# A change to a kernel

A Trainium2 kernel in raw Bass. Each change is traced through the code before it is run; then its result is given, and at the end why.

## The kernel

This version passes the check below. Parts that the changes do not touch are left out, as marked.

~~~python
from contextlib import ExitStack
import numpy as np
import concourse.bass as bass
from concourse import mybir
F32 = mybir.dt.float32
I32 = mybir.dt.int32
BF16 = mybir.dt.bfloat16
ALU = mybir.AluOpType
ACT = mybir.ActivationFunctionType
AX = mybir.AxisListType
P = 128
DEPTH = 4
TPG = 4
# ... lines 14 to 16 left out
        self.eng, self.sem, self.n, self.i, self.per = eng, sem, 0, None, 0
    def value(self):
        return self.n if self.i is None else self.i * self.per + (self.n - self.start * self.per)
    def link(self, ins):
        ins.then_inc(self.sem, 1)
        self.n += 1
        self.eng.wait_ge(self.sem, self.value())
    def enter(self, i, per, start=0):
        self.i, self.per, self.at, self.start = i, per, self.n, start
# ... lines 26 to 28 left out
def build(nc, a, out):
    N, D = a["x"].shape
    E = a["src"].shape[0]
    NT = -(-N // P)
    LAST = N - (NT - 1) * P
    EP = next(p for p in range(P, 0, -1) if E % p == 0)
    EC = E // EP
    H, _, O = a["L0_gnn_Ws"].shape
    R = a["L1_gnn_rel_emb"].shape[0]
    NE, _, FH = a["L0_ffn_w1"].shape
# ... lines 39 to 43 left out
    A0 = D + H
# ... lines 45 to 47 left out
    CH = 5
    NCH = NT // CH
    SELECTED = max(1, N // 2) - 1
# ... lines 51 to 58 left out
    def sb(name, shape, dt=F32, c=ctx):
        return c.enter_context(nc.sbuf_tensor(name, shape, dt))
# ... lines 61 to 63 left out
    def sem(name):
        phase_sems.append(nc.alloc_semaphore(name=name))
        return phase_sems[-1]
# ... lines 67 to 78 left out
    own = [sb(f"own{l}", [P, NT, h, 3], BF16) for l, h in enumerate((H, 1))]
    own_f = [sb(f"own_f{l}", [P, 2, NT, h]) for l, h in enumerate((H, 1))]
    iota = sb("iota", [P, R])
    ones = sb("ones", [P, P])
    before = sb("before", [P, P])
# ... lines 84 to 136 left out
    class Dense:
# ... lines 138 to 170 left out
        def scalar_std(self, act, i, t0, n):
# ... lines 172 to 174 left out
            nc.scalar.activation(var, var, ACT.Sqrt, bias=eps[:, :], scale=1.0 / D).then_inc(self.std, 1)
# ... lines 176 to 185 left out
        def scaled(self, act, at):
# ... lines 187 to 190 left out
            nc.scalar.activation(self.xn[:, r, :], X[:, bass.ds(t, 1), :].rearrange("p a d -> p (a d)"), ACT.Identity,
                                 bias=norm_of[:, 1, bass.ds(t, 1)], scale=norm_of[:, 3, bass.ds(t, 1)])\
# ... lines 193 to 236 left out
    class Sort:
        def __init__(self, tag, c, rows, cols, buckets, unit, units, oh=None, run=None, psum=None):
# ... lines 239 to 246 left out
            self.totals, self.sums = sem(tag + "_totals"), sem(tag + "_sums")
        def tensor(self, pe):
            pe.wait_ge(self.totals, 1)
# ... lines 250 to 252 left out
        def vector(self, dve, link, bucket, tile_of_unit, where, parts, placed):
            B, rows, cols, v = self.B, self.rows, self.cols, nc.vector
            oh, run, s, si = self.oh, self.run, self.small, self.smalli
            full = [rows, B, cols]
# ... lines 257 to 263 left out
            v.tensor_tensor(self.tot[:, :], run[:, :, cols - 1], s[0:rows, 5, :], ALU.subtract)\
                .then_inc(self.totals, 1)
# ... lines 266 to 292 left out
    CB = 25
    NBLK = EC // CB
    NB = NT + 1
    CK = 8
    PIECE = 4096
    COLS = 4 * CK
    ROWS = -(-(EP * CB + NT * 2 * (CK - 1)) // COLS)
    SROWS = ROWS + -ROWS % 16
    KC = COLS // CK
# ... lines 302 to 306 left out
    ST = [g * TPG for g in GROUPS]
    UNITS_L = [s // u for s, u in zip(ST, TPUS)]
    FIELDS = (2, 2)
    KINDS = (1, 2)
    assert max(ST) <= TILES
    NUM = 10 * NBLK * NB + NBLK * KC * NB
    ones_b = sb("ones_b", [P, P], BF16)
    before_b = sb("before_b", [P, P], BF16)
    quad = sb("quad", [P, KC])
# ... lines 316 to 318 left out
    rec_d = [[dram(f"records{l}_{i}", (CHUNKS + NBLK * SROWS * KC, CK * FIELDS[l]), F32) for i in range(COPIES[l])]
# ... lines 320 to 326 left out
    relcol = sb("relcol", [P, 2, 3], BF16)
    relcol_f = sb("relcol_f", [P, 2, 2])
    def span(flat, at, n, *shape):
# ... lines 330 to 335 stand in the diff
            self.hot, self.run = (m[0:EP, :].rearrange("p (k b c) -> p k b c", k=NBLK, b=NB) for m in (hot, run))
# ... lines 337 to 342 stand in the diff
            self.pos = sb(tag + "pos", [EP, 3, EC], I32, c=c)
            self.chunk = sb(tag + "chunk", [P, NBLK, KC], I32, c=c)
            self.small = sb(tag + "small", [P, 6, NB], c=c)
            self.smalli = sb(tag + "smalli", [P, 2, NB], I32, c=c)
            self.chunkf = sb(tag + "chunkf", [P, NBLK, KC], c=c)
            self.unitf = sb(tag + "unitf", [P, 4], c=c)
        def count_signals(self):
            tag = f"s{self.l}_"
            self.totals, self.counted = sem(tag + "totals"), sem(tag + "counted")
# ... lines 352 to 355 left out
        def keep_moves(self):
            tag = f"s{self.l}_"
            self.marked, self.put, self.kept, self.landed, self.merged, self.turned = (
                sem(tag + n) for n in ("marked", "put", "kept", "landed", "merged", "turned"))
# ... lines 360 to 364 left out
            link(v.tensor_copy(keyb[:, :], keyi[:, :]))
        def mark_buckets(self, link, keyb):
            v = nc.vector
# ... lines 368 to 388 stand in the diff
            v.tensor_copy(self.tot[:, :, 0:1], end[:, :, 0:1])
            return v.tensor_tensor(self.tot[:, :, 1:], end[:, :, 1:], end[:, :, 0:NB - 1], ALU.subtract)
        def count(self, pe, total, earlier):
            flat = self.tot[:, :, :].rearrange("p k b -> p (k b)")
# ... lines 393 to 398 stand in the diff
                parts = [work[:, j * nn:(j + 1) * nn] for j in range(10)]
                at = 10 * nn
            else:
# ... lines 402 to 410 stand in the diff
                return m.rearrange("p (b k) -> p b k", k=NBLK)
            return flat, numi, within, by_block, by_bucket
        def starts(self, link, work, total, earlier):
            v = nc.vector
            nn = NBLK * NB
            flat, numi, within, by_block, by_bucket = self.views(work)
            size, run, start = (by_block(flat[j]) for j in range(3))
            ahead = by_bucket(flat[7])
            link(v.tensor_copy(by_bucket(flat[4]), by_block(total[:, 0:nn]).rearrange("p k b -> p b k")))
            link(v.tensor_tensor_scan(flat[5], flat[4], flat[4], 0.0, ALU.add, ALU.max))
            link(v.tensor_tensor(flat[6], flat[5], flat[4], ALU.subtract))
            link(v.tensor_tensor(ahead, by_bucket(flat[6]),
                                 by_bucket(flat[6])[:, :, 0:1].to_broadcast([P, NB, NBLK]), ALU.subtract))
# ... lines 424 to 429 left out
            link(v.tensor_tensor(by_block(flat[0]).rearrange("p k b -> p b k"), by_bucket(flat[5]), by_bucket(flat[6]),
                                 ALU.subtract))
            link(v.tensor_tensor_scan(flat[1], flat[0], flat[0], 0.0, ALU.add, ALU.max))
            link(v.tensor_tensor(flat[2], flat[1], flat[0], ALU.subtract))
            link(v.tensor_tensor(start[:, 1:, :], start[:, 1:, :],
                                 run[:, 0:NBLK - 1, NB - 1:NB].to_broadcast([P, NBLK - 1, NB]), ALU.subtract))
            link(v.scalar_tensor_tensor(by_block(flat[3]).rearrange("p k b -> p b k"), by_bucket(flat[6]), -float(CK),
                                        ahead, ALU.mult, ALU.add))
            base = self.base[:, :, :]
# ... lines 439 to 445 stand in the diff
            s, si = self.small, self.smalli
            per = self.tpu * P // CK
            link(v.tensor_scalar(si[:, 0, :], by_bucket(flat[5])[:, :, NBLK - 1], float(per - 1), None, ALU.add))
# ... lines 449 to 451 left out
            link(v.tensor_tensor(s[:, 4, :], s[:, 3, :], s[:, 2, :], ALU.subtract))
            link(v.tensor_scalar(s[:, 5, :], s[:, 4, :], float(per), None, ALU.mult))
        def chunks(self, link, work):
            v, s = nc.vector, self.small
            flat, numi, within, by_block, by_bucket = self.views(work)
            start = by_block(flat[2])
            moved = by_bucket(flat[6])
            link(v.tensor_tensor(moved, moved, s[:, 5, :].unsqueeze(2).to_broadcast([P, NB, NBLK]), ALU.add))
            delta, step = by_block(flat[7]), by_block(flat[5])
            link(v.tensor_tensor(delta, moved.rearrange("p b k -> p k b"), start, ALU.subtract))
            link(v.tensor_copy(delta[:, :, NT], dump[:, :]))
            link(v.tensor_copy(flat[5], flat[7]))
            link(v.tensor_tensor(step[:, :, 1:], delta[:, :, 1:], delta[:, :, 0:NT], ALU.subtract))
            full = [P, NBLK, KC, NB]
            link(v.tensor_tensor(within, quad[:, :].unsqueeze(1).unsqueeze(3).to_broadcast(full),
                                 start.unsqueeze(2).to_broadcast(full), ALU.is_ge))
            link(v.tensor_tensor(within, within, step.unsqueeze(2).to_broadcast(full), ALU.mult))
            link(v.tensor_reduce(self.chunkf[:, :, :], within, AX.X, ALU.add))
            v.tensor_tensor(self.chunk[:, :, :], self.chunkf[:, :, :],
                            quad[:, :].unsqueeze(1).to_broadcast([P, NBLK, KC]), ALU.add).then_inc(self.addressed, 1)
        def unit_starts(self, link, work):
# ... lines 473 to 475 left out
            begun = self.views(work)[0][7][:, 0:nu * NT].rearrange("p (u b) -> p u b", b=NT)
# ... lines 477 to 479 left out
            v.tensor_scalar(self.unitf[:, 0:nu], self.unitf[:, 0:nu], -1.0, None, ALU.add).then_inc(self.unit_ready, 1)
        def select(self, link, k, n, chosen, hot=None):
            v = nc.vector
# ... lines 483 to 488 stand in the diff
                link(v.tensor_tensor(picked, picked, self.hot[:, blocks, :, :], ALU.mult))
            else:
                runs = self.flat_run[0:EP, k * NB * CB:(k + 1) * NB * CB]
                steps = hot.rearrange("p b c -> p (b c)")
                v.tensor_copy(steps[:, 0:1], runs[:, 0:1])
                link(v.tensor_tensor(steps[:, 1:], runs[:, 1:], runs[:, 0:NB * CB - 1], ALU.subtract))
                link(v.tensor_tensor(picked, picked, hot.unsqueeze(1), ALU.mult))
            link(v.tensor_reduce(self.pos[:, 0, at].rearrange("p (k c) -> p k c", c=CB),
                                 picked.rearrange("p k b c -> p k c b"), AX.X, ALU.max))
# ... lines 498 to 503 stand in the diff
            link(v.tensor_copy(numi, self.field[:, :, 0]))
            for j, part in enumerate((-PIECE, (PIECE - 1) & ~63, 63)):
                link(v.tensor_scalar(places, numi, part, None, ALU.bitwise_and))
                link(v.tensor_copy(planes[:, :, j], places))
            link(v.tensor_copy(planes[:, :, 3], self.field[:, :, 1]))
            self.planes = planes
        def mark(self, dve, link, k, rows, cols, moved):
            v = nc.vector
            at = slice(k * CB, (k + 1) * CB)
# ... lines 513 to 521 stand in the diff
                return
            full = [EP, CB, COLS]
            if k >= 1:
                dve.wait_ge(self.marked, k)
            link(v.tensor_tensor(cols[:, :, :], self.pos[:, 2, at].unsqueeze(2).to_broadcast(full),
                                 iota[0:EP, 0:COLS].unsqueeze(1).to_broadcast(full), ALU.is_equal))
            source = self.field if self.planes is None else self.planes
            full = [EP, CB, source.shape[2], COLS]
            v.tensor_tensor(moved[:, k % bufs, :, :, :], cols[:, :, :].unsqueeze(2).to_broadcast(full),
                            source[:, at, :].unsqueeze(3).to_broadcast(full), ALU.mult).then_inc(self.marked, 1)
        def mark_parts(self, link, k, cols, moved, number):
            v = nc.vector
            half = cols.shape[1]
            for lo in range(0, CB, half):
                n = min(half, CB - lo)
                at = slice(k * CB + lo, k * CB + lo + n)
                full = [EP, n, COLS]
                link(v.tensor_tensor(cols[:, 0:n, :], self.pos[:, 2, at].unsqueeze(2).to_broadcast(full),
                                     number[0:EP, 0:COLS].unsqueeze(1).to_broadcast(full), ALU.is_equal))
                full = [EP, n, self.planes.shape[2], COLS]
                ins = v.tensor_tensor(moved[:, 0, lo:lo + n, :, :], cols[:, 0:n, :].unsqueeze(2).to_broadcast(full),
                                      self.planes[:, at, :].unsqueeze(3).to_broadcast(full), ALU.mult)
# ... lines 544 to 553 stand in the diff
                                moved[:, k % bufs, c, :, :].rearrange("p f c -> p (f c)"),
                                start=(c == 0), stop=(c == CB - 1))
            ins.then_inc(self.put, 1)
        def keep(self, act, k, psum, ordered):
            act.wait_ge(self.put, k + 1)
            nc.scalar.activation(ordered[0:ROWS, k, :, :],
                                 psum[0:ROWS, 0:self.nf * COLS].rearrange("p (f c) -> p c f", f=self.nf),
                                 ACT.Copy).then_inc(self.kept, 1)
        def keep_planes(self, dve, k, psum, ordered):
            v = nc.vector
            dve.wait_ge(self.put, k + 1)
            plane = psum[0:ROWS, 0:4 * COLS].rearrange("p (f c) -> p c f", f=4)
            v.tensor_reduce(ordered[0:ROWS, k, :, 0], plane[:, :, 0:3], AX.X, ALU.add)
            v.tensor_copy(ordered[0:ROWS, k, :, 1], plane[:, :, 3]).then_inc(self.kept, 1)
        def scatter(self, pool, k, ordered, some=range(4)):
            n = COPIES[self.l]
            if some[0] == 0:
                pool.wait_ge(self.kept, k + 1)
                if k >= n:
                    pool.wait_ge(self.scattered[k % n], 16 * KC * (k // n))
            for j in some:
# ... lines 575 to 578 left out
        def load(self, sp, copies):
            n = COPIES[self.l]
            for i, lines in enumerate(copies):
                sp.wait_ge(self.scattered[i], 16 * KC * -(-(NBLK - i) // n))
# ... lines 583 to 592 left out
        def turn(self, pe, lines, banks):
            self.whole(pe)
            pe.wait_ge(self.kept, NBLK)
# ... lines 596 to 626 left out
        def turn_units(self, pe, psum):
            pe.wait_ge(self.unit_ready, 1)
            for j in range(4 // self.tpu):
                ins = pe.matmul(psum[:, j * P:(j + 1) * P], self.unitf[:, j:j + 1].to_broadcast([P, P]), ident[:, :],
                                start=True, stop=True)
            ins.then_inc(self.unit_turned, 1)
        def keep_units(self, dve, psum):
            dve.wait_ge(self.unit_turned, 1)
            n = 512 // self.tpu
            nc.vector.tensor_copy(unit_tile[self.l][:, :], psum[:, 0:n]).then_inc(self.unit_kept, 1)
    segi = sb("segi", [P, max(ST)], I32)
    c1 = ctx.enter_context(ExitStack())
    hot_run = sb("hot_run", [P, 2, NBLK * NB * CB], BF16, c=c1)
    flat_hot, flat_run = hot_run[:, 0, :], hot_run[:, 1, :]
    es1 = EdgeSort(1, flat_hot, flat_run, sb("field1", [EP, EC, FIELDS[1]], c=c1),
                   sb("tot1", [EP, NBLK, NB], BF16, c=c1))
    keyb1 = sb("keyb1", [EP, EC], BF16, c=c1)
    with ExitStack() as c:
        raw = sb("raw", [EP, 3, EC], I32, c=c)
        elem = sb("elem", [EP, EC], c=c)
        psS = ps("sort_ps", [P, 3, 512], c)
        es = EdgeSort(0, flat_hot, flat_run, sb("field0", [EP, EC, FIELDS[0]], c=c),
                      sb("tot0", [EP, NBLK, NB], BF16, c=c))
        es.keep_places(c)
# ... lines 651 to 661 stand in the diff
        chosen = sb("chosen", [EP, 2, NB, CB], c=c)
        ordered = sb("ordered0", [P, NBLK, COLS, FIELDS[0]], c=c)
        lines = sb("lines0", [P, TILES // P, P * FIELDS[0]], c=c)
        lines_b = span(work, 0, P, TILES // P, P * FIELDS[0])
# ... lines 666 to 672 stand in the diff
        sources = sem("sources_loaded")
        chain = sem("chain1")
        dn = Dense("ln0", c, W0)
        wcat = sb("wcat", [P, KD, W0], c=c)
# ... lines 677 to 683 stand in the diff
            def _(sp):
                flat = "(p c) -> p c"
                sp.dma_start(raw[:, 0, :], a["src"].rearrange(flat, p=EP)).then_inc(sources, 16)
                sp.dma_start(raw[:, 1, :], a["dst"].rearrange(flat, p=EP)).then_inc(loaded, 16)
                sp.dma_start(elem[:, :], a["edge_weight"].rearrange(flat, p=EP)).then_inc(loaded, 16)
# ... lines 689 to 706 left out
                def store(s, dyn):
                    t, q, r = dn.locate(s, dyn, 0)
                    sp.wait_ge(fready, t + 1)
                    sp.dma_start(table0[bass.ds(t * P, P), :], frow[:, r, :]).then_inc(fstored[r], 16)
# ... lines 711 to 715 left out
            def _(pool):
                g = nc.gpsimd
                g.memset(ones_b[:, :], 1.0).then_inc(consts, 1)
                g.memset(ident[:, :], 0.0).then_inc(consts, 1)
                g.memset(before[:, :], 1.0).then_inc(consts, 1)
                g.memset(ones[:, :], 1.0).then_inc(consts, 1)
# ... lines 722 to 736 left out
                g.affine_select(out=padrow[:, NT - 1:NT], in_=padrow[:, NT - 1:NT], compare_op=ALU.is_gt, fill=1.0,
                                base=LAST, pattern=[[0, 1]], channel_multiplier=-1).then_inc(consts, 1)
                pool.wait_ge(consts, 13)
                g.tensor_copy(before_b[:, :], before[:, :]).then_inc(consts, 1)
                g.tensor_copy(ident_b[:, :], ident[:, :]).then_inc(consts, 1)
                g.tensor_copy(iota_b[:, :], iota[:, :]).then_inc(consts, 1)
                g.memset(blank[:, :], 0.0).then_inc(blank_set, 1)
                g.memset(ordered[:, :, :, :], 0.0).then_inc(blank_set, 1)
                pool.wait_ge(blanked, 48)
                pool.wait_ge(es.addressed, 1)
                for k in range(NBLK):
                    es.scatter(pool, k, ordered)
                pool.wait_ge(es.put, NBLK)
                es.load(pool, (lines[:, :, :], lines_b))
            @block.vector
            def _(dve):
# ... lines 753 to 757 left out
                dve.wait_ge(sources, 16)
                es.buckets(link, keyi, keyb, raw[:, 0, :])
                es.mark_buckets(link, keyb)
# ... lines 761 to 767 stand in the diff
                def attention(part, off):
                    aw = awb[:, :, part * O:(part + 1) * O]
                    for j in range(KD):
# ... lines 771 to 773 left out
                    link(v.tensor_tensor(awprod[:, :, :], biasrow[:, 0:D].rearrange("p (h o) -> p h o", h=H),
                                         aw, ALU.mult))
                    return v.tensor_reduce(biasrow[:, D + off:D + off + H], awprod[:, :, :], AX.X, ALU.add)
# ... lines 777 to 786 stand in the diff
                        es.keep_units(dve, psS[:, 0, :])
                        dve.wait_ge(wloaded, 16 * (KD + 2))
                    if k in (7, 9):
# ... lines 790 to 798 left out
                def features(at):
# ... lines 800 to 802 left out
                    v.tensor_tensor(frow[:, r, :], dn.psF[:, r % 2, 0:A0], biasrow[:, 0:A0], ALU.add)\
                        .then_inc(fready, 1)
                    v.tensor_tensor(own_f[0][:, 0, bass.ds(t, 1), :].rearrange("p a h -> p (a h)"),
                                    dn.psF[:, r % 2, A0:W0], biasrow[:, A0:W0], ALU.add).then_inc(dn.used, 1)
                    if isinstance(t, int) and t == NT - 4:
                        es.merge(dve, (lines[:, :, :], lines_b))
                    if isinstance(t, int) and t == NT - 2:
                        es.number_rows(dve, link, lines, rowi[:, :, :], rowb)
# ... lines 811 to 813 left out
                es.unpack(dve, link, banks, seg[0][:, :], other[0][:, :], (weight0[:, :],))
            @block.scalar
            def _(act):
                act.wait_ge(consts, 16)
# ... lines 818 to 832 stand in the diff
                dn.run_pe(pe, wcat)
                es.turn(pe, lines, banks)
    end_phase()
    def edge_phase(l, c, table, width, accw, acc, heads, post):
# ... lines 837 to 839 left out
        rows = sb(tag + "rows", [P, DEPTH, TPG, width + (R // 2 if l else 0)], c=c)
# ... lines 841 to 850 left out
        names = ("oh_ready", "ohT_ready", "own_e", "own_used", "score", "weight", "payload",
                 "summed", "added", "gidx_ready", "counted", "table_done", "acc_zero", "weight_kept")
        S = {n: sem(tag + n) for n in names}
# ... lines 854 to 863 left out
        with nc.Block() as block:
# ... lines 865 to 981 left out
            def _(pe):
# ... lines 983 to 997 left out
                def step(s, dyn):
# ... lines 999 to 1015 left out
                    if last is not None:
# ... lines 1017 to 1020 left out
                        pe.wait_ge(S["counted" if l else "oh_ready"], g + 1)
# ... lines 1022 to 1030 left out
    with ExitStack() as c2:
        acc0 = sb("acc0", [P, NT, A0], c=c2)
        with ExitStack() as c:
# ... lines 1034 to 1041 left out
            def l0_bulk(dve, S, link):
# ... lines 1043 to 1045 left out
                full = [P, ST[0], H]
# ... lines 1047 to 1082 left out
            spaced = sem("l0_spaced")
            def l0_hot(act, at, rows, oh, S):
# ... lines 1085 to 1087 left out
                for t in range(TPG):
                    ins = nc.scalar.activation(apart[:, t, :], iota[:, 0:P], ACT.Abs, scale=-1.0,
                                               bias=seg[0][:, bass.ds(g * TPG + t, 1)])
                ins.then_inc(spaced, 1)
                if not isinstance(g, int) or g >= DEPTH:
                    act.wait_ge(S["summed"], g - (DEPTH - 1))
                act.wait_ge(spaced, g + 1)
# ... lines 1095 to 1130 left out
            def l1_hot(q, r):
                if r % 2 == 0:
                    b = (q - 1) * 2 + r // 2
                    hold(nc.vector, "dve")
                    nc.vector.tensor_scalar(es1.hot[:, :, bass.ds(b, 1), :].rearrange("p k a c -> p k (a c)"),
                                            keyb1[:, :].rearrange("p (k c) -> p k c", c=CB),
                                            iota[0:EP, bass.ds(b, 1)], None, ALU.is_equal).then_inc(bucket_marked, 1)
            def l1_runs(q, r):
                n = NB * CB
                if r % 2 == 0:
                    k = (q - (1 + HOT_TURNS)) * 2 + r // 2
                    nc.vector.wait_ge(bucket_marked, NB)
# ... lines 1143 to 1158 left out
        with ExitStack() as c:
# ... lines 1160 to 1192 left out
            shifted, exped, moved = sem("shifted"), sem("exped"), sem("moved")
            LEAD = CH + 3
            with nc.Block() as block:
# ... lines 1196 to 1222 left out
                def _(dve):
# ... lines 1224 to 1245 left out
                    def finish(i):
                        dn.inverse(dve, link, i, i * CH, CH)
                        dn.shift(i * CH, CH).then_inc(moved, 1)
# ... lines 1249 to 1262 left out
                    full = [P, NT, NE]
# ... lines 1264 to 1267 left out
                    v.tensor_tensor(prob[:, :, :], prob[:, :, :], over(col[:, 0, :]), ALU.subtract).then_inc(shifted, 1)
# ... lines 1269 to 1295 left out
                    def mark_slots(lo, hi):
# ... lines 1297 to 1310 left out
                        for j in range(2):
                            at = slice(j * NT, (j + 1) * NT)
                            full = [P, NT, P]
# ... lines 1314 to 1328 left out
                def _(act):
                    act.wait_ge(es1.counted, 1)
                    nc.scalar.activation(counts[:, 0, :], psE[:, 0, 0:NBLK * NB], ACT.Copy)
                    nc.scalar.activation(counts[0:EP, 1, :], psE[0:EP, 1, 0:NBLK * NB], ACT.Copy).then_inc(counts_kept, 1)
# ... lines 1333 to 1335 left out
                    for s in range(-3, NT):
# ... lines 1337 to 1339 left out
                        if 0 <= s + 2 < NT:
                            act.wait_ge(moved, (s + 2) // CH + 1)
# ... lines 1342 to 1368 left out
            with ExitStack() as cc:
                held = hot_run[:, 0, 0:NBLK * NB * CB // 2 * 2].bitcast(F32)
# ... lines 1371 to 1384 left out
                half = spent[:, :].bitcast(BF16)
# ... lines 1386 to 1560 left out
    with ExitStack() as c4:
# ... lines 1562 to 1564 left out
        with ExitStack() as c:
            wl = sb("wl", [P, KD, 2 * D], c=c)
            with ExitStack() as cc:
                dn = Dense("ln2", cc, W1)
                wn = sb("wn", [P, KD, W1], c=cc)
                frow = sb("frow1", [P, CH, T1 // 2], c=cc)
# ... lines 1571 to 1582 left out
                moved = sem("norm_moved")
                LEAD = CH + 3
                with nc.Block() as block:
                    @block.sync
                    def _(sp):
# ... lines 1588 to 1598 left out
                        def store(s, dyn):
                            t, q, r = dn.locate(s, dyn, 0)
                            sp.wait_ge(fready, t + 1)
                            sp.dma_start(table1[bass.ds(t * P, P), :], frow[:, r, :]).then_inc(fstored[r], 16)
# ... lines 1603 to 1612 left out
                    def _(dve):
# ... lines 1614 to 1636 left out
                        def finish(i):
                            dn.inverse(dve, link, i, i * CH, CH)
                            dn.shift(i * CH, CH).then_inc(moved, 1)
                        def rests(at):
                            t, q, r = at
                            dve.wait_ge(high_ready, t + 1)
                            v.tensor_tensor(rest1[:, r, :], dn.psF[:, r % 2, 0:D], parts[:, r, 2 + 2 * D:T1],
                                            ALU.subtract).then_inc(dn.used, 1)
                        def lows(at):
                            t, q, r = at
                            dve.wait_ge(mid_ready, t + 1)
                            v.tensor_tensor(parts[:, r, 2 + D:2 + 2 * D], rest1[:, r, :], parts[:, r, 2:2 + D],
                                            ALU.subtract).then_inc(fready, 1)
# ... lines 1650 to 1679 left out
                    def _(act):
                        def step(s, dyn):
# ... lines 1682 to 1685 left out
                            if s + 2 >= 0 and s + 2 < NT:
                                act.wait_ge(moved, (s + 2) // CH + 1)
# ... lines 1688 to 1745 left out
            def l1_counts(act, at, rows, oh, S):
                g, q, r = at
                counts = rows[:, r, :, :].bitcast(BF16)
                act.wait_ge(S["counted"], g)
                hold(act, "act")
                for t in range(TPG):
                    ins = nc.scalar.activation(away[:, t, :], iota_b[:, :], ACT.Abs, scale=-1.0,
                                               bias=etype1[:, bass.ds(g * TPG + t, 1)])
# ... lines 1754 to 1756 left out
                nc.scalar.activation(counts[:, :, T1:T1 + R], away[:, :, :], ACT.Relu, scale=-1.0, bias=ones[:, 0:1])\
                    .then_inc(S["counted"], 1)
# ... lines 1759 to 1774 left out
            def l1_shift(dve, v, at, rows, psA, sc, S, fetched):
# ... lines 1776 to 1778 left out
                v.tensor_tensor(s, s, s, ALU.subtract).then_inc(S["score"], 1)
# ... lines 1780 to 1826 left out
            def l1_product(pe, out, oh, rows, r, t, start, stop):
                lhs, row = oh[:, r, t, :], rows[:, r, t, :].bitcast(BF16)
# ... lines 1829 to 1915 left out
    with ExitStack() as c:
        dn = Dense("ln4", c, 1)
        FT = -(-SELECTED // P)
        BITS, DIGITS = 4, 32 // 4
        WAYS = 1 << BITS
# ... lines 1921 to 1942 left out
        place = sb("place", [P, 6, NT], c=c)
        totals = sb("totals", [P, 2 * NT], c=c)
# ... lines 1945 to 1949 left out
        held = sb("row_part", [P, FT], c=c)
# ... lines 1951 to 1960 left out
        moved, zready, scored, stored = sem("z_moved"), sem("z_ready"), sem("z_scored"), sem("z_stored")
        counted, totalled = sem("digit_counted"), sem("digit_totalled")
# ... lines 1963 to 1969 left out
        with nc.Block() as block:
# ... lines 1971 to 1993 left out
            def _(pool):
# ... lines 1995 to 1999 left out
                g.affine_select(out=real[:, FT - 1:FT], in_=real[:, FT - 1:FT], compare_op=ALU.is_gt, fill=0.0,
                                base=SELECTED - (FT - 1) * P, pattern=[[0, 1]], channel_multiplier=-1)\
# ... lines 2002 to 2019 left out
            def _(dve):
# ... lines 2021 to 2024 left out
                dn.shift(0, NT).then_inc(moved, 1)
# ... lines 2026 to 2052 left out
                full = [P, WAYS - 1, NT]
                for d in range(DIGITS):
# ... lines 2055 to 2058 left out
                    v.tensor_reduce(level[:, 0, :], reach[:, :, :], AX.X, ALU.add).then_inc(counted, 1)
# ... lines 2060 to 2062 left out
                    total = psCount[:, 0:WAYS - 1]
# ... lines 2064 to 2100 left out
                for i in range(NCH):
                    at = slice(i * CH, (i + 1) * CH)
                    v.tensor_tensor(low_hot[:, at, :], placei[:, 1, at].unsqueeze(2).to_broadcast([P, CH, P]),
                                    iota[:, 0:P].unsqueeze(1).to_broadcast([P, CH, P]), ALU.is_equal).then_inc(slotted, 1)
# ... lines 2105 to 2120 left out
            def _(act):
                ready_table(act, ACT.Sqrt)
                dn.scalar_std(act, 0, 0, NT)
                act.wait_ge(moved, 1)
                for t in range(NT):
                    nc.scalar.activation(Z[:, t, 0:D], X[:, t, :], ACT.Identity, bias=norm_of[:, 1, t:t + 1],
                                         scale=norm_of[:, 3, t:t + 1]).then_inc(zready, 1)
                ready_table(act, ACT.Gelu_apprx_tanh)
                def keep(k):
                    act.wait_ge(turned, k + 1)
                    nc.scalar.activation(zT[:, :, k * P:(k + 1) * P],
                                         psT[:, k % 2, 0:D].rearrange("p (a b) -> p a b", a=KD), ACT.Copy).then_inc(zTc, 1)
# ... lines 2133 to 2135 left out
                for i, tiles in enumerate(chunks):
                    half = len(tiles) * P // 2
                    after = list(chunks[i + 1]) if i + 1 < len(chunks) else []
                    for n in range(NH):
# ... lines 2140 to 2143 left out
                        nc.scalar.activation(hid[:, i % 2, m, h * half:(h + 1) * half], psHid[:, h, 0:half],
                                             ACT.Gelu_apprx_tanh, bias=b1[:, m:m + 1]).then_inc(gelu, 1)
# ... lines 2146 to 2148 left out
            def _(pe):
                for d in range(DIGITS):
                    pe.wait_ge(counted, d + 1)
                    pe.matmul(psCount[:, 0:WAYS - 1], ones[:, :], level[:, 0, :], start=True, stop=True)\
                        .then_inc(totalled, 1)
                for i, rows in enumerate((mask[:, 0, :], mask[:, 3, :])):
                    pe.wait_ge(marked, i + 1)
                    pe.matmul(psSlot[:, 0:NT], before[:, :], rows, start=True, stop=True)
                    pe.matmul(psSlot[:, NT:2 * NT], ones[:, :], rows, start=True, stop=True).then_inc(prefixed, 1)
# ... lines 2158 to 2172 left out
                for i, tiles in enumerate(chunks):
                    half = len(tiles) * P // 2
# ... lines 2175 to 2218 left out
~~~

## The check

Each version is built for the chip and then run in the instruction-level simulator with its race detector on. The run must end, and the outputs must be finite and agree with the reference within bounds. A version can fail by a data race, a semaphore race, a deadlock, NaN or inf, wrong values, a read of memory that it has not written, or a refusal by the build. The simulator fills memory that was never written with NaN and refuses most reads of bytes that still belong to an earlier tile.

## Change 1, to the kernel above

~~~diff
--- before.py
+++ after.py
@@ -330,6 +330,8 @@
         names = " ".join("abcd"[:len(shape)])
         return flat[0:shape[0] if n is None else n, at:at + int(np.prod(shape))]\
             .rearrange(f"p ({names}) -> p {names}", **dict(zip("abcd", shape)))
+    ACT_HOTS = 3 * CB // 4
+    FIRST_HOT = 3
     class EdgeSort:
         def __init__(self, l, hot, run, field, tot):
             self.l, self.tpu, self.nf = l, TPUS[l], FIELDS[l]
@@ -337,6 +339,7 @@
             self.flat_hot, self.flat_run = hot, run
             self.field, self.tot, self.planes, self.number = field, tot, None, None
             self.kept_numbers = None
+            self.posf, self.late = None, False
         def keep_places(self, c):
             tag = f"s{self.l}_"
             self.base = sb(tag + "base", [EP, NBLK, NB], c=c)
@@ -368,21 +371,21 @@
             for b in range(NB):
                 ins = v.tensor_scalar(self.hot[:, :, b, :], keyb[:, :].rearrange("p (k c) -> p k c", c=CB), float(b),
                                       None, ALU.is_equal)
-            link(ins)
+                if b in (NB // 2 - 1, NB - 1):
+                    ins.then_inc(self.totals, 1)
         def pack(self, link, keyi, key, other):
             v = nc.vector
             link(v.tensor_scalar(keyi[:, :], key, P - 1, None, ALU.bitwise_and))
             link(v.tensor_scalar(self.field[:, :, 0], keyi[:, :], 1.0, float(PIECE), ALU.add, ALU.mult))
             link(v.tensor_tensor(self.field[:, :, 0], self.field[:, :, 0], other, ALU.add))
-        def runs(self, link):
+        def scan(self, link, lo, hi):
             v = nc.vector
             n = NB * CB
-            for k in range(NBLK):
+            for k in range(lo, hi):
                 at = slice(k * n, (k + 1) * n)
                 ins = v.tensor_tensor_scan(self.flat_run[0:EP, at], self.flat_hot[0:EP, at], self.flat_hot[0:EP, at],
                                            0.0, ALU.add, ALU.max)
             link(ins)
-            return self.totals_of_runs()
         def totals_of_runs(self):
             v = nc.vector
             end = self.run[:, :, :, CB - 1]
@@ -393,6 +396,16 @@
             pe.matmul(total[:, 0:NBLK * NB], ones_b[0:EP, :], flat, start=True, stop=True)
             pe.matmul(earlier[0:EP, 0:NBLK * NB], before_b[0:EP, 0:EP], flat, start=True, stop=True)\
                 .then_inc(self.counted, 1)
+        def count_marks(self, pe, total, earlier):
+            half = NB // 2
+            for h in range(2):
+                pe.wait_ge(self.totals, h + 1)
+                some = slice(h * half, (h + 1) * half)
+                for c in range(CB):
+                    for out, lhs, n in ((total, ones_b[0:EP, :], P), (earlier, before_b[0:EP, 0:EP], EP)):
+                        ins = pe.matmul(out[0:n, 0:NBLK * NB].rearrange("p (k b) -> p k b", k=NBLK)[:, :, some], lhs,
+                                        self.hot[:, :, some, c], start=(c == 0), stop=(c == CB - 1))
+            ins.then_inc(self.counted, 1)
         def views(self, work):
             nn = NBLK * NB
             if self.kept_numbers is None:
@@ -402,9 +415,10 @@
                 spare = [work[:, j * nn:(j + 1) * nn] for j in range(6)]
                 keep = [self.kept_numbers[:, j * nn:(j + 1) * nn] for j in range(4)]
                 parts = spare[0:2] + keep[0:1] + spare[2:4] + keep[1:4] + spare[4:6]
-                at = self.buffer_at
+                at = 0
             flat, numi = parts[0:8], [m.bitcast(I32) for m in parts[8:10]]
-            within = work[:, at:at + NBLK * KC * NB].rearrange("p (k j b) -> p k j b", k=NBLK, j=KC)
+            area = work[:, at:at + NBLK * KC * NB] if self.kept_numbers is None else self.steps[:, :]
+            within = area.rearrange("p (k j b) -> p k j b", k=NBLK, j=KC)
             def by_block(m):
                 return m.rearrange("p (k b) -> p k b", k=NBLK)
             def by_bucket(m):
@@ -439,7 +453,8 @@
             level = base.rearrange("p k b -> p (k b)")
             link(v.scalar_tensor_tensor(level, flat[2][0:EP, :], float(CK), earlier[0:EP, 0:nn], ALU.mult, ALU.add))
             link(v.scalar_tensor_tensor(level, flat[3][0:EP, :], -1.0, level, ALU.add, ALU.add))
-            link(v.tensor_tensor(base[:, :, 1:], base[:, :, 1:], self.run[:, :, 0:NB - 1, CB - 1], ALU.subtract))
+            if not self.late:
+                link(v.tensor_tensor(base[:, :, 1:], base[:, :, 1:], self.run[:, :, 0:NB - 1, CB - 1], ALU.subtract))
         def units(self, link, work):
             v = nc.vector
             flat, numi, within, by_block, by_bucket = self.views(work)
@@ -483,6 +498,9 @@
             at, blocks = slice(k * CB, (k + n) * CB), slice(k, k + n)
             full = [EP, n, NB, CB]
             picked = chosen[:, 0:n, :, :]
+            if self.late:
+                base = self.base[:, blocks, 1:]
+                link(v.tensor_tensor(base, base, self.run[:, blocks, 0:NB - 1, CB - 1], ALU.subtract))
             link(v.tensor_tensor(picked, self.run[:, blocks, :, :], self.base[:, blocks, :].unsqueeze(3).to_broadcast(full),
                                  ALU.add))
             if hot is None:
@@ -498,6 +516,8 @@
             v.tensor_scalar(self.pos[:, 1, at], self.pos[:, 0, at], COLS.bit_length() - 1, None,
                             ALU.arith_shift_right)
             link(v.tensor_scalar(self.pos[:, 2, at], self.pos[:, 0, at], COLS - 1, None, ALU.bitwise_and))
+            if self.posf is not None:
+                v.tensor_copy(self.posf[:, at], self.pos[:, 1, at]).then_inc(self.picked, 1)
         def split(self, link, numi, planes):
             v = nc.vector
             places = self.pos[:, 0, :]
@@ -513,9 +533,11 @@
             bufs = rows.shape[1]
             if k >= bufs:
                 dve.wait_ge(self.put, k - bufs + 1)
-            full = [EP, CB, ROWS]
+            own = ACT_HOTS if self.posf is not None and k >= FIRST_HOT else 0
+            full = [EP, CB - own, ROWS]
             number = iota if self.number is None else self.number
-            v.tensor_tensor(rows[:, k % bufs, :, :], self.pos[:, 1, at].unsqueeze(2).to_broadcast(full),
+            v.tensor_tensor(rows[:, k % bufs, own:, :],
+                            self.pos[:, 1, k * CB + own:(k + 1) * CB].unsqueeze(2).to_broadcast(full),
                             number[0:EP, 0:ROWS].unsqueeze(1).to_broadcast(full), ALU.is_equal)
             if self.number is not None:
                 self.mark_parts(link, k, cols, moved, number)
@@ -544,10 +566,22 @@
                 if lo + n < CB:
                     link(ins)
             ins.then_inc(self.marked, 1)
-        def place(self, pe, k, rows, moved, psum):
+        def row_hots(self, act, k, rows):
+            act.wait_ge(self.picked, (k + 1) // 2 + 1)
+            act.wait_ge(self.put, k - 1)
+            at = rows[:, k % 2, 0:ACT_HOTS, :]
+            for c in range(ACT_HOTS):
+                ins = nc.scalar.activation(at[:, c, :], iota[0:EP, 0:ROWS], ACT.Abs, scale=-1.0,
+                                           bias=self.posf[:, k * CB + c:k * CB + c + 1])
+            ins.then_inc(self.spaced, 1)
+            act.wait_ge(self.spaced, k - FIRST_HOT + 1)
+            nc.scalar.activation(at, at, ACT.Relu, scale=-1.0, bias=ones[0:EP, 0:1]).then_inc(self.row_hot, 1)
+        def place(self, pe, k, rows, moved, psum, held=1):
             pe.wait_ge(self.marked, k + 1)
-            if k >= 1:
-                pe.wait_ge(self.kept, k)
+            if self.posf is not None and k >= FIRST_HOT:
+                pe.wait_ge(self.row_hot, k - FIRST_HOT + 1)
+            if k >= held:
+                pe.wait_ge(self.kept, k - held + 1)
             bufs, width = rows.shape[1], moved.shape[3] * COLS
             for c in range(CB):
                 ins = pe.matmul(psum[0:ROWS, 0:width], rows[:, k % bufs, c, :],
@@ -651,11 +685,13 @@
         es.count_signals()
         es.start_signals()
         es.keep_moves()
+        es.late, es.posf = True, elem
+        es.picked, es.spaced, es.row_hot = sem("s0_picked"), sem("s0_spaced"), sem("s0_row_hot")
         keyi = sb("keyi", [EP, EC], I32, c=c)
         keyb = sb("keyb", [EP, EC], BF16, c=c)
         work = sb("work", [P, 2 * CB * (ROWS + FIELDS[0] * COLS)], c=c)
         es.kept_numbers = sb("kept_numbers", [P, 4 * NBLK * NB], c=c)
-        es.buffer_at = CB * ROWS
+        es.steps = sb("chunk_steps", [P, NBLK * KC * NB], c=c)
         rows = work[0:EP, 0:2 * CB * ROWS].rearrange("p (k c r) -> p k c r", k=2, c=CB)
         moved = work[0:EP, 2 * CB * ROWS:].rearrange("p (k c f j) -> p k c f j", k=2, c=CB, f=FIELDS[0])
         cols = sb("cols", [EP, CB, COLS], c=c)
@@ -666,7 +702,7 @@
         rowi = sb("row_numbers0", [P, TILES // P, P], I32, c=c)
         rowb = sb("row_out0", [P, TILES // P, KINDS[0], P], BF16, c=c)
         blank = sb("blank", [P, CHUNKS // P * CK * FIELDS[1]], c=c)
-        assert 6 * NBLK * NB <= es.buffer_at and NBLK * KC * NB <= es.buffer_at
+        assert 6 * NBLK * NB <= CB * ROWS
         blank_set, blanked = sem("blank_set"), sem("blanked")
         banks = [psS[:, f, :] for f in range(FIELDS[0])]
         loaded, xloaded, consts, zeroed = sem("edges_loaded"), sem("x_loaded"), sem("consts"), sem("x_zeroed")
@@ -677,7 +713,8 @@
         awb = sb("awb", [P, H, 2 * O + 1], c=c)
         biasrow = sb("biasrow", [P, W0], c=c)
         awprod = sb("awprod", [P, H, O], c=c)
-        frow = sb("frow", [P, CH, A0], c=c)
+        assert CH * A0 <= NBLK * KC * NB
+        frow = es.steps[:, 0:CH * A0].rearrange("p (r a) -> p r a", r=CH)
         wloaded, wready, fready, fstored = sem("wloaded"), sem("wready"), sem("fready"), [sem(f"fst{r}") for r in range(CH)]
         with nc.Block() as block:
             @block.sync
@@ -761,7 +798,9 @@
                 dve.wait_ge(loaded, 48)
                 es.pack(link, keyi, raw[:, 0, :], raw[:, 1, :])
                 link(v.tensor_copy(es.field[:, :, 1], elem[:, :]))
-                es.runs(link).then_inc(es.totals, 1)
+                EARLY = 8
+                dve.wait_ge(es.totals, 2)
+                es.scan(link, 0, EARLY)
                 dve.wait_ge(es.counted, 1)
                 es.starts(link, work, psS[:, 0, :], psS[:, 1, :])
                 es.select(link, 0, 1, chosen)
@@ -777,10 +816,14 @@
                 for k in range(NBLK):
                     es.mark(dve, link, k, rows, cols, moved)
                     if k == 0:
+                        es.select(link, 1, 2, chosen)
+                    if k == 1:
                         es.units(link, work)
                         es.chunks(link, work)
-                    if k % 2 == 0 and k + 1 < NBLK:
-                        es.select(link, k + 1, 2, chosen)
+                    if k % 2 == 1 and k + 2 < NBLK:
+                        if k + 4 > EARLY:
+                            es.scan(link, max(k + 2, EARLY), k + 4)
+                        es.select(link, k + 2, 2, chosen)
                     if k == 3:
                         es.unit_starts(link, work)
                     if k == 5:
@@ -818,15 +861,16 @@
                 ready_table(act, ACT.Sqrt)
                 act.wait_ge(blank_set, 2)
                 for k in range(NBLK):
-                    es.keep(act, k, psS[:, 2, :], ordered)
+                    if FIRST_HOT <= k + 1 < NBLK:
+                        es.row_hots(act, k + 1, rows)
+                    es.keep(act, k, psS[:, 2 - k % 2, :], ordered)
                 dn.run_act(act)
             @block.tensor
             def _(pe):
                 pe.wait_ge(consts, 16)
-                pe.wait_ge(es.totals, 1)
-                es.count(pe, psS[:, 0, :], psS[:, 1, :])
+                es.count_marks(pe, psS[:, 0, :], psS[:, 1, :])
                 for k in range(NBLK):
-                    es.place(pe, k, rows, moved, psS[:, 2, :])
+                    es.place(pe, k, rows, moved, psS[:, 2 - k % 2, :], 2)
                     if k == 3:
                         es.turn_units(pe, psS[:, 0, :])
                 pe.wait_ge(wready, 2)
~~~

### Trace

1. The hunks, in order.
- New constants `ACT_HOTS = 3 * CB // 4` = 18 and `FIRST_HOT = 3`.
- New attributes `posf`, `late`.
- `mark_buckets` increments `totals` at two buckets and loses its `link`; `runs` becomes `scan(lo, hi)`.
- New `count_marks`: PE sums `hot` into PSUM banks 0 and 1.
- `views`: `within` moves to `self.steps` when `kept_numbers` is set.
- `starts`: the run subtraction is skipped if `late`. `select` does it per block, then copies row numbers to `posf` and increments `picked`.
- `mark` writes only entries 18..24 for k >= 3. New `row_hots` on ACT writes entries 0..17; semaphores `spaced`, `row_hot`.
- `place` gains `held`; banks alternate as `2 - k % 2`.
- Allocations: `chunk_steps`; `posf` is `elem`; `frow` is a view of `steps`; three semaphores.
- Vector, scalar and tensor schedules follow these.

2. Sizes. `CH * NCH` tiles make up NT. `l1_hot` marks two buckets a turn and a wait needs `bucket_marked` = NB, which fits an even NB; NT = 25 and NB = 26 fit both. The values of NT and HOT_TURNS are left out. An odd NB would leave the last bucket uncounted in `count_marks`, but nothing printed suggests one. The old `select(k + 1, 2)` on every even k with `k + 1 < NBLK` fills `[EP, 2, ...]`, so it fits only an odd NBLK, and `k in (7, 9)` makes it at least 11. NBLK = 15 is taken for hand runs.

3. `mark_buckets` to PE. Increments land at b = 12 and b = 25. PE waits `totals` >= h + 1 and reads `hot[:, :, 0:13, c]`, then `13:26`. Are earlier marks done when b = 12 signals? The VectorE queue is strict FIFO, so the last mark's completion covers the earlier ones. All increments come from DVE in order, so no foreign increment can meet a wait. With the `link` gone, `pack` writes `keyi` and `field`; `mark_buckets` read only `keyb`. DVE then executes `dve.wait_ge(es.totals, 2)` before `scan` reads `hot`. Closed.

4. `count_marks` accumulation. `total` is bank 0, `earlier` bank 1, so the interleaved groups are in different banks. Within a bank the second half's `start=(c == 0)` clears the bits of the whole 2 KiB bank. Does that harm the first half? The Trainium skill's PSUM page says only bits are cleared and data stays; half 0 has already had its c = 24 matmul and gets no more. Half 1 opens after half 0 ends. Each output has 15 × 13 = 195 columns, and 15 × 26 = 390 fits 512. Operands are bf16 in SBUF on partitions 0..EP-1 with steps inside the partition: legal. The sum over c of `hot` equals the former `tot`, in fp32. `ones_b` and `before_b` are covered by `consts` 16. `counted` goes up after the last matmul; matmuls complete in order. Closed.

5. `scan` coverage. First `scan(0, 8)`. In the loop: k = 1 has 5 > 8 false, selects 3,4; k = 3 has 7 false, selects 5,6; k = 5 has 9 > 8, scans 8 only, selects 7,8; k = 7 scans 9,10 and selects them; k = 11 scans 13,14 and selects them; k = 13 has 15 < 15 false. Blocks 0, then 1,2, are selected before the loop and at k = 0. Every block is scanned once, before its select, and selected before its mark: mark(3) follows the select at k = 1.

6. `late`. Does any reader of `base` precede the subtraction? `starts` writes `base` and `select` reads it; `units` and `chunks` use flat[2], [5], [6], [7]. `select` subtracts `run[:, blocks, 0:NB - 1, CB - 1]` once per block, linked, before the add. The values equal the old ones. `es1` keeps `late` False.

7. `within`. `units` and `chunks` now run after mark(1), when both row slots are live. `chunks` touches flat[2], [5], [6], [7], all in `kept_numbers`, and `within`, now in `steps`. The spare parts in slot 0 are used in `starts`, ahead of mark(0) on the same engine. `unit_starts` uses flat[7]; its lines 477 to 479 are left out. The `within` reads end with a linked `tensor_reduce` at k = 1, and `frow` is first written by `features` later on the same DVE, then stored after `fready`. The assertion bounds its size. `frow[:, r, :]` indexes a three-dimensional view with the r that also indexes the Python list `fstored`. Growth is the difference between `steps` and the old `frow`, small; the total cannot be formed.

8. `posf`. `elem` is float32, its DMA is covered by `loaded` 48, and its read into `field` is linked before the first `select`. In `select`, `pos[:, 1, at]` is written, then the linked `pos[:, 2, at]` follows, so the copy reads finished data. `picked` counts: blocks 0 → 1; 1,2 → 2; 3,4 → 3; 5,6 → 4. `row_hots(3)` and `(4)` wait for 3, `(5)` and `(6)` for 4. It matches at each k.

9. Row slots. `row_hots(k)` waits `put` >= k - 1, meaning place(k-2), the last reader of slot k % 2, has finished. DVE waits the same count and writes entries 18..24 with `pos` from `k * CB + 18`, shape `[EP, 7, ROWS]`. The areas are disjoint. ACT's 18 Abs ops give |row - iota|; `spaced` reaches k - 2 after call k, and the wait is `k - FIRST_HOT + 1` = k - 2. Relu(1 - d) gives 1 at d = 0 and 0 at any whole d >= 1, as `is_equal` did. `iota` and `ones` are written before `consts` 16, which ACT awaits. The Trainium skill's ScalarE page puts relu and abs in every table set, so Sqrt's set serves. `place` waits `row_hot` k - 2, right for call k.

10. PSUM banks in the loop. k even uses bank 2, odd uses bank 1. place(1) overwrites `earlier`; it waits `marked` 2, issued after `starts` on DVE. With `held` = 2, place(k) waits `kept` k - 1: keep(k-2), the former reader of that bank. k = 2 waits 1; k = 14 waits 13. While ACT reads one bank, PE writes the other. `turn_units` writes bank 0, last read in `starts`. `turn` into banks 0 and 1 waits `kept` NBLK. No collision.

11. Deadlock? ACT's order is keep(0), keep(1), row_hots(3), keep(2), row_hots(4), keep(3). row_hots(3) needs `picked` 3 (DVE iteration 1, after mark(1), which waits on no `put`) and `put` 2. place(1) needs only `marked` 2. place(3) needs `row_hot` 1, `marked` 4 and `kept` 2, all reachable; mark(3) needs `put` 2. At k = 4 ACT row_hots(5) needs `picked` 4 from DVE iteration 3 and `put` 4; place(3) needs `kept` 2, already given. DVE at k = 5 selects 7,8 and then waits `unit_turned`, given after place(3) with `unit_ready` from k = 3. At the end row_hots(14) runs before keep(13): `put` 13 needs place(12), which needs `kept` 11, given. The pool's `addressed` comes at k = 1, and no DVE wait in the loop depends on a scatter. No cycle.

12. Weighing. No fault was found. The riskiest access is ACT's write of entries 0..17 in a live row slot, closed by `act.wait_ge(self.put, k - 1)` and by PE's wait on `row_hot`. Next is the second half's bit clear in `count_marks`, closed by half 0 having ended. Residual doubt lies in NB's parity, omitted lines and space. The forecast is a pass.

Verdict before the run: it passes the check (chance of passing: 84 in 100).

### Result

The version passed the check. It also gave the right result on a Trainium2 chip.

## Why change 1 passed

A near version failed with a data race:

~~~text
RaceCondition: Single-core race (core 0)
WRITE(work) without proper synchronization with prior op READ(work) which is PE instruction #126, but this WRITE is only synchronized with PE instructions through #100.
Prior Instruction I-1635 :  PE Matmult wait:S[s0_marked]>=2 out=[dt.float32@sort_ps_set+512:[[1536, 109], [1, 64]]] in=[dt.float32@work_set+7050:[[8650, 125], [1, 64]], dt.float32@work_set+2725:[[8650, 125], [1, 109]]] start_tensor_calc=True stop_tensor_calc=False tile_size=(128, 128) tile_position=(0, 0) 
[cut]
~~~

From that version to this one:

~~~diff
--- before.py
+++ after.py
@@ -416,7 +416,8 @@
                 keep = [self.kept_numbers[:, j * nn:(j + 1) * nn] for j in range(4)]
                 parts = spare[0:2] + keep[0:1] + spare[2:4] + keep[1:4] + spare[4:6]
-                at = self.buffer_at
+                at = 0
             flat, numi = parts[0:8], [m.bitcast(I32) for m in parts[8:10]]
-            within = work[:, at:at + NBLK * KC * NB].rearrange("p (k j b) -> p k j b", k=NBLK, j=KC)
+            area = work[:, at:at + NBLK * KC * NB] if self.kept_numbers is None else self.steps[:, :]
+            within = area.rearrange("p (k j b) -> p k j b", k=NBLK, j=KC)
             def by_block(m):
                 return m.rearrange("p (k b) -> p k b", k=NBLK)
@@ -685,5 +686,5 @@
         es.start_signals()
         es.keep_moves()
-        es.late, es.posf = True, sb("s0_row_of_edge", [EP, EC], c=c)
+        es.late, es.posf = True, elem
         es.picked, es.spaced, es.row_hot = sem("s0_picked"), sem("s0_spaced"), sem("s0_row_hot")
         keyi = sb("keyi", [EP, EC], I32, c=c)
@@ -691,5 +692,5 @@
         work = sb("work", [P, 2 * CB * (ROWS + FIELDS[0] * COLS)], c=c)
         es.kept_numbers = sb("kept_numbers", [P, 4 * NBLK * NB], c=c)
-        es.buffer_at = CB * ROWS
+        es.steps = sb("chunk_steps", [P, NBLK * KC * NB], c=c)
         rows = work[0:EP, 0:2 * CB * ROWS].rearrange("p (k c r) -> p k c r", k=2, c=CB)
         moved = work[0:EP, 2 * CB * ROWS:].rearrange("p (k c f j) -> p k c f j", k=2, c=CB, f=FIELDS[0])
@@ -702,5 +703,5 @@
         rowb = sb("row_out0", [P, TILES // P, KINDS[0], P], BF16, c=c)
         blank = sb("blank", [P, CHUNKS // P * CK * FIELDS[1]], c=c)
-        assert 6 * NBLK * NB <= es.buffer_at and NBLK * KC * NB <= es.buffer_at
+        assert 6 * NBLK * NB <= CB * ROWS
         blank_set, blanked = sem("blank_set"), sem("blanked")
         banks = [psS[:, f, :] for f in range(FIELDS[0])]
@@ -713,5 +714,6 @@
         biasrow = sb("biasrow", [P, W0], c=c)
         awprod = sb("awprod", [P, H, O], c=c)
-        frow = sb("frow", [P, CH, A0], c=c)
+        assert CH * A0 <= NBLK * KC * NB
+        frow = es.steps[:, 0:CH * A0].rearrange("p (r a) -> p r a", r=CH)
         wloaded, wready, fready, fstored = sem("wloaded"), sem("wready"), sem("fready"), [sem(f"fst{r}") for r in range(CH)]
         with nc.Block() as block:
~~~

The easiest place to break is the scratch `within` that `chunks` writes. Before the change, `chunks` ran at `k == 0`, when only row slot 0 of `work` was marked, so `at = self.buffer_at` (`CB * ROWS` = 25 × 109 = 2725) pointed at the idle slot 1. Now it runs at `k == 1`, after mark(1), and PE may be reading both slots. The line that keeps this right is `area = ... else self.steps[:, :]`, a separate buffer.

The near version kept `within` at 2725. Its message shows the prior read: the matmul that waits `s0_marked` >= 2, with operands at work+2725 (row slot 1) and work+7050 (5450 + 1600, slot 1 of `moved`), output in bank 1. That is place(1), c = 0. The numbers agree: `count_marks` issues 2 × 25 × 2 = 100 matmuls, place(0) 25, so #126 is the first of place(1). DVE was synchronized with PE only through #100, the `counted` wait. The message as shown does not print the writing instruction, but the code leaves one candidate. A DVE write over slot 1 that is ordered only by the `counted` wait and comes after mark(1) is the first `within` write in `chunks`; the next marks and `row_hots(3)` wait on `put`. The other lines that differ give `posf` and `frow` other buffers, neither of them in `work`.

The deciding rule comes from the message and the code: a write over bytes PE reads needs a wait covering that read. The `flat` parts `chunks` touches (2, 5, 6, 7) are safe in `kept_numbers`.

The trace in hindsight. The forecast was right. Step 7 decided it: "`units` and `chunks` now run after mark(1), when both row slots are live", with `within` in `steps`; it closes the exact hazard of the near version. Step 12 ranked the ACT write into row slots as riskiest; its closing lines hold, but the near run points to `within`. NBLK = 15 in step 2 was a guess, though odd and within `6 * NBLK * NB <= CB * ROWS`; ROWS = 109 with EP = 125 leaves NT = 24 or 25, and tiles taken in chunks of CH = 5 leave NT = 25 and NB = 26. Steps 2, 7 and 12 left parity, omitted lines and space open: the build and run settle them for this configuration. Step 3 rests completion order on the strict FIFO queue and not on the DRAIN, which the Trainium skill's VectorE page says is no data-visibility fence; one correct chip run does not prove that order.

To carry over. When a step that uses scratch inside a double-buffered area moves to a later loop trip, recheck which slots another engine may still be reading at the new trip, and whether any wait covers those reads.
